# A change to a kernel

A Trainium2 kernel in Tile for eight cores. Each change is traced through the code before it is run; then its result is given, and at the end why.

## The inputs

From the reference program:

~~~python
kernel_name = 'mk_conv_preact_d2_conv_nchw128_3c73a5'
~~~

The reference program's inputs, by name, type and shape, before any split over the cores:

~~~text
x: bfloat16 [8, 128, 256, 256]
L0_conv_theta_s: bfloat16 [128, 2]
L0_conv_w_dw: bfloat16 [128]
L0_conv_w_pw: bfloat16 [128, 128]
L1_conv_w_c1: bfloat16 [128, 512]
L1_conv_b_c1: bfloat16 [128]
L1_conv_bn1_g: bfloat16 [128]
L1_conv_bn1_b: bfloat16 [128]
L1_conv_dw_w: bfloat16 [128, 1, 3, 3]
L1_conv_dw_b: bfloat16 [128]
L1_conv_gn_g: bfloat16 [128]
L1_conv_gn_b: bfloat16 [128]
L1_conv_pw1_w: bfloat16 [128, 128]
L1_conv_pw1_b: bfloat16 [128]
L1_conv_pw2_w: bfloat16 [128, 128]
L1_conv_pw2_b: bfloat16 [128]
L1_conv_w_c2: bfloat16 [512, 128]
L1_conv_b_c2: bfloat16 [512]
L1_conv_bn2_g: bfloat16 [512]
L1_conv_bn2_b: bfloat16 [512]
~~~

## The kernel

This version passes the check below. Parts that the changes do not touch are left out, as marked.

~~~python
import numpy as np
import concourse.bass as bass
from concourse import mybir
from concourse.libnrt import (
    PhysicalAddress,
    get_dma_mask_from_physical,
    logical_to_physical_core_id,
)
f32 = mybir.dt.float32
bf = mybir.dt.bfloat16
A = mybir.ActivationFunctionType
ALU = mybir.AluOpType
ET = mybir.EngineType
PSUM = bass.MemoryType.PSUM
GROUPS = [list(range(8))]
NBLK = 32
HW = 65536
CH = 8192
def input_shard_spec():
    return {"x": (("core_a", "core_b", "hbm"), None, None, None)}
def _consts():
    c = np.arange(128)
    sel = np.zeros((128, 4, 128), np.float32)
    for g in range(4):
        for m in range(128):
            sel[32 * g + m % 32, g, m] = 1.0
    e32 = (c[:, None] % 32 == np.arange(32)[None, :]).astype(np.float32)
    g4 = (c[:, None] // 4 == c[None, :] // 4).astype(np.float32) / 4.0
    return sel.reshape(128, 512), e32, g4, np.eye(128, dtype=np.float32)
def kernel(tc, ins, outs):
    nc = tc.nc
    V, S, T, PL = nc.vector, nc.scalar, nc.tensor, nc.gpsimd
# ... lines 33 to 35 left out
    def cload(tile, arr, name):
        t = nc.inline_tensor(np.ascontiguousarray(arr, dtype=np.float32), name=name)
        nc.gpsimd.dma_start(tile, t[:, :])
    with tc.tile_pool(name="const", bufs=1) as cp, tc.tile_pool(name="big", bufs=1) as bp:
        B = bp.tile([128, NBLK, 2048], bf, name="B")
        ident = cp.tile([128, 128], bf, name="ident")
        ph = cp.tile([128, 128], bf, name="ph")
        mh = cp.tile([128, 128], bf, name="mh")
        g4 = cp.tile([128, 128], f32, name="g4")
        ones = cp.tile([128, 128], f32, name="ones")
        pw2T = cp.tile([128, 128], bf, name="pw2T")
        c2f = cp.tile([128, 4, 128], f32, name="c2f")
        c2b = cp.tile([128, 4, 128], bf, name="c2b")
        wc2 = cp.tile([128, 4, 128], bf, name="wc2")
        Wg1 = cp.tile([128, 4, 128], bf, name="Wg1")
        W1s = cp.tile([128, 4, 128], bf, name="W1s")
        D2 = cp.tile([128, 9, 32], bf, name="D2")
        vec = cp.tile([128, 96], f32, name="vec")
        vused = [0]
        def nv(n=1):
            a = vused[0]
            vused[0] += n
            assert vused[0] <= 96
            return vec[:, a : a + n]
        def rstd_of(var, eps):
            r = nv()
            V.tensor_scalar(r, var, eps, None, op0=ALU.add)
            PL.tensor_tensor(r, r, mhalf[:, 0:1], op=ALU.pow)
            return r
        mhalf = nv(4)
        V.memset(mhalf, -0.5)
        dbq = nv(4)
        A12 = nv(2)
        A3 = nv()
        bn1g, bn1b = nv(), nv()
        bn2g, bn2b = nv(4), nv(4)
        with tc.tile_pool(name="early", bufs=1) as ep, tc.tile_pool(name="stream", bufs=3) as sp, tc.tile_pool(
            name="psA", bufs=2, space=PSUM
        ) as pp:
            def pspair():
                return pp.tile([128, 2, 512], f32, name="ppair", tag="ppair", bufs=4)
            def two():
                a, b = pspair(), pspair()
                return (a, b), (lambda i: (a, b)[i // 2][:, i % 2, :])
            sel = ep.tile([128, 4, 128], f32, name="sel")
            selb = ep.tile([128, 4, 128], bf, name="selb")
            e32 = ep.tile([128, 32], bf, name="e32")
            D = ep.tile([128, 2, 2, 32], bf, name="D")
            DL = ep.tile([128, 2, 32], bf, name="DL")
            DR = ep.tile([128, 2, 32], bf, name="DR")
            cb = ep.tile([128, 1], mybir.dt.int32, name="cb")
            idf = ep.tile([128, 16], f32, name="idf")
            idx = ep.tile([128, 16], mybir.dt.int32, name="idx")
            ms = ep.tile([128, 4], f32, name="ms")
            wt = ep.tile([128, 4], f32, name="wt")
            W0wd = ep.tile([128, 128], f32, name="W0wd")
            Wp = ep.tile([128, 4, 128], f32, name="Wp")
            W0s = ep.tile([128, 128], bf, name="W0s")
            Wq = ep.tile([128, 4, 128], bf, name="Wq")
            stx = ep.tile([128, 128, 6], f32, name="stx")
            raw = ep.tile([128, 128 * 8], bf, name="raw")
            svec = ep.tile([128, 64], bf, name="svec")
            sv = ep.tile([128, 64], f32, name="sv")
            th = svec[:, 0:2]
            nc.sync.dma_start(th, ins["L0_conv_theta_s"][:, :])
            PL.iota(cb[:], pattern=[[0, 1]], base=0, channel_multiplier=HW)
            V.tensor_scalar(ms[:, 0:2], th, 0.0, None, op0=ALU.is_gt)
            V.tensor_scalar(ms[:, 2:4], ms[:, 0:2], -1.0, 1.0, op0=ALU.mult, op1=ALU.add)
            my, mx = ms[:, 0:1], ms[:, 1:2]
            base = idf[:, 14:15]
            own = idf[:, 15:16]
            V.tensor_copy(own, cb[:])
            V.scalar_tensor_tensor(base, my, -256.0, own, op0=ALU.mult, op1=ALU.add)
            V.tensor_tensor(base, base, mx, op=ALU.subtract)
            V.tensor_scalar(idf[:, 0:1], base, 257.0, None, op0=ALU.add)
            for k in range(1, 8):
                V.tensor_scalar(idf[:, k : k + 1], base, float(k * CH), None, op0=ALU.add)
            V.tensor_copy(idx[:, 0:8], idf[:, 0:8])
            case = ep.tile([128, 4], f32, name="case")
            for i in range(4):
                a_, b_ = ms[:, 2 - 2 * (i // 2) : 3 - 2 * (i // 2)], ms[:, 3 - 2 * (i % 2) : 4 - 2 * (i % 2)]
                V.tensor_tensor(case[:, i : i + 1], a_, b_, op=ALU.mult)
            FL = ep.tile([128, 514], bf, name="FL")
            xch = ins["x"][:, :, :, :].rearrange("n c h w -> (n c) (h w)")
            def ends(dst, f):
                V.memset(FL[:, 257 * f : 257 * f + 257], 0.0)
                nc.sync.dma_start(FL[:, 257 - 257 * f : 514 - 257 * f], xch[:, (HW - 257) * f : (HW - 257) * f + 257])
                for i in range(4):
                    o = 257 - 256 * (i // 2) - i % 2
                    sl, cs = FL[:, o : o + 257], case[:, i : i + 1]
                    if i == 0:
                        V.tensor_scalar(dst, sl, cs, None, op0=ALU.mult)
                    else:
                        V.scalar_tensor_tensor(dst, sl, cs, dst, op0=ALU.mult, op1=ALU.add)
            xflat = ins["x"][:, :, :, :].rearrange("n c h w -> (n c h w)").rearrange("(e u) -> e u", u=1)
            def gather(dst, i):
                PL.indirect_dma_start(
                    dst,
                    None,
                    xflat,
                    bass.IndirectOffsetOnAxis(ap=idx[:, i : i + 1], axis=0),
                    oob_is_err=False,
                )
            chunks = []
            def load_chunk(k):
                xc = sp.tile([128, 8456], bf, name="xc", tag="xc")
                if k == 0:
                    gather(xc[:, 257 : CH + 257], 0)
                    ends(xc[:, 0:257], 0)
                elif k == 7:
                    gather(xc[:, 0:CH], 7)
                    ends(xc[:, CH : CH + 257], 1)
                    V.memset(xc[:, CH + 257 : CH + 258], 0.0)
                else:
                    gather(xc[:, 0 : CH + 257], k)
                return xc
            cload(e32[:], e32_np, "ce32")
            OH = ep.tile([128, 8, 64], bf, name="OH")
            cload(OH[:].rearrange("p a b -> p (a b)"), np.repeat(np.eye(128, 8), 64, axis=1), "coh")
            chunks.append(load_chunk(0))
            chunks.append(load_chunk(1))
            def vload(col, name, n=1):
                src = ins[name]
                if n == 1:
                    nc.scalar.dma_start(svec[:, col : col + 1], src[:].rearrange("(c u) -> c u", u=1))
                else:
                    nc.scalar.dma_start(svec[:, col : col + n], src[:].rearrange("(b c) -> c b", c=128))
# ... lines 163 to 182 left out
            ncol = dwc + 9
            cload(ident[:], id_np, "cid")
            cload(ph[:], id_np * 0.5, "cph")
            cload(mh[:], id_np * -0.5, "cmh")
            cload(sel[:].rearrange("p a b -> p (a b)"), sel_np, "csel")
            cload(g4[:], g4_np, "cg4")
            V.tensor_copy(selb[:], sel[:])
            V.memset(ones[:], 1.0 / 512.0)
            rw = lambda i, n=1: raw[:, 128 * i : 128 * (i + n)]
            nc.scalar.dma_start(rw(0), ins["L0_conv_w_pw"][:, :])
            nc.scalar.dma_start(rw(1, 4), ins["L1_conv_w_c1"][:, :])
            nc.scalar.dma_start(rw(5), ins["L1_conv_pw1_w"][:, :])
            nc.scalar.dma_start(rw(6), ins["L1_conv_pw2_w"][:, :])
            nc.scalar.dma_start(wc2[:], ins["L1_conv_w_c2"][:, :].rearrange("(b p) c -> p b c", p=128))
            tc.keep_in_program_order(V.tensor_copy(sv[:, 0:2], svec[:, 0:2]))
            tc.keep_in_program_order(V.tensor_copy(sv[:, 2:ncol], svec[:, 2:ncol]))
            def vv(nm):
                c0, n = vc[nm]
                return sv[:, c0 : c0 + n]
            wyx = ep.tile([128, 2, 3], f32, name="wyx")
            tmp6 = ep.tile([128, 2, 3], f32, name="tmp6")
            for k in range(3):
                V.tensor_scalar(wyx[:, :, k], sv[:, 0:2], -1.0, float(-(k - 1)), op0=ALU.mult, op1=ALU.add)
            V.tensor_scalar(tmp6[:], wyx[:], -1.0, None, op0=ALU.mult)
            V.tensor_tensor(wyx[:], wyx[:], tmp6[:], op=ALU.max)
            V.tensor_scalar(wyx[:], wyx[:], -1.0, 1.0, op0=ALU.mult, op1=ALU.add)
            V.tensor_scalar(wyx[:], wyx[:], 0.0, None, op0=ALU.max)
            tap = ep.tile([128, 9], f32, name="tap")
            for ky in range(3):
                V.tensor_scalar(tap[:, 3 * ky : 3 * ky + 3], wyx[:, 1, :], wyx[:, 0, ky : ky + 1], None, op0=ALU.mult)
            V.tensor_tensor(wt[:, 2:4], ms[:, 0:2], sv[:, 0:2], op=ALU.subtract)
            V.tensor_scalar(wt[:, 0:2], wt[:, 2:4], -1.0, 1.0, op0=ALU.mult, op1=ALU.add)
            for dy in range(2):
                for dx in range(2):
                    V.tensor_scalar(
                        D[:, dy, dx, :], e32[:], wt[:, 2 * dy : 2 * dy + 1], wt[:, 2 * dx + 1 : 2 * dx + 2],
                        op0=ALU.mult, op1=ALU.mult,
                    )
                V.tensor_scalar(DL[:, dy, :], D[:, dy, 0, :], ms[:, 3:4], None, op0=ALU.mult)
                V.tensor_scalar(DR[:, dy, :], D[:, dy, 1, :], ms[:, 1:2], None, op0=ALU.mult)
            for k in range(8):
                xc = chunks[k]
                for j in range(4):
                    b = 4 * k + j
                    pss, pq = two()
                    for n4 in range(4):
                        for g in range(4):
                            for q in range(4):
                                dy, dx = n4 % 2, (n4 // 2) ^ (q == 0)
                                c0 = 1 if (q == 0 and dx == 0) else 0
                                c1 = 63 if (q == 3 and dx == 1) else 64
                                o = 256 * (8 * j + dy) + dx
                                T.matmul(
                                    pq(g)[32 * q : 32 * q + 32].rearrange("p (r c) -> p r c", c=64)[:, :, c0:c1],
                                    D[32 * g : 32 * g + 32, dy, dx, :],
                                    xc[32 * g : 32 * g + 32, o : o + 2048].rearrange("p (r c) -> p r c", c=256)[
                                        :, :, 64 * q + c0 : 64 * q + c1
                                    ],
                                    start=(n4 == 0),
                                    stop=(n4 == 3),
                                    tile_position=(32 * g, 32 * q),
                                )
                    for r in range(4):
                        V.bn_stats(stx[:, 4 * b + r, :], xc[:, 2048 * j + 512 * r : 2048 * j + 512 * r + 512])
                    for h in range(2):
                        S.activation(
                            B[:, b, 1024 * h : 1024 * h + 1024], pss[h][:].rearrange("p a b -> p (a b)"), A.Identity
                        )
                pss, pq = two()
                for dy in range(2):
                    for g in range(4):
                        for q, W_, off in ((0, DL, 0), (3, DR, 256)):
                            o = 256 * dy + off
                            T.matmul(
                                pq(g)[32 * q : 32 * q + 32, 0:32],
                                W_[32 * g : 32 * g + 32, dy, :],
                                xc[32 * g : 32 * g + 32, o : o + 31 * 256 + 1 : 256],
                                start=(dy == 0),
                                stop=(dy == 1),
                                tile_position=(32 * g, 32 * q),
                            )
                Bk = B[:, 4 * k : 4 * k + 4, :].rearrange("p n (g r c) -> p g n r c", g=4, c=64)
                for q, cc_ in ((0, 0), (3, 63)):
                    for g in range(4):
                        v = Bk[32 * q : 32 * q + 32, g, :, :, cc_]
                        V.tensor_tensor(
                            v, v, pq(g)[32 * q : 32 * q + 32, 0:32].rearrange("p (n r) -> p n r", n=4), op=ALU.add
                        )
                if k == 7:
                    tst = ep.tile([128, 6], f32, name="tst")
                    V.bn_stats(tst[:], xc[:, CH : CH + 258])
                if k + 2 < 8:
                    chunks.append(load_chunk(k + 2))
                if k == 1:
                    pt, pt2 = pspair(), pspair()
                    T.matmul(pt[:, 0, 0:128], rw(0), ident[:], start=True, stop=True)
                    for i in range(4):
                        T.matmul(pt[:, 1, 128 * i : 128 * i + 128], rw(1 + i), ident[:], start=True, stop=True)
                    T.matmul(pt[:, 0, 128:256], rw(5), ident[:], start=True, stop=True)
                    T.matmul(pt[:, 0, 256:384], rw(6), ident[:], start=True, stop=True)
                    for i in range(4):
                        T.matmul(pt2[:, 0, 128 * i : 128 * i + 128], wc2[:, i, :], ident[:], start=True, stop=True)
                    V.tensor_scalar(W0wd[:], pt[:, 0, 0:128], vv("L0_conv_w_dw"), None, op0=ALU.mult)
                    V.tensor_copy(pw2T[:], pt[:, 0, 256:384])
                    V.tensor_copy(c2f[:].rearrange("p a b -> p (a b)"), pt2[:, 0, :])
                    V.tensor_copy(c2b[:].rearrange("p a b -> p (a b)"), pt2[:, 0, :])
                    band = ep.tile([128, 4, 128], f32, name="band")
                    V.tensor_copy(band[:].rearrange("p a b -> p (a b)"), pt[:, 1, :])
                    hs = ep.tile([128, 4, 128], f32, name="hs")
                    for i, (u, w, o) in enumerate(
                        [(0, 1, ALU.add), (2, 3, ALU.add), (0, 1, ALU.subtract), (2, 3, ALU.subtract)]
                    ):
                        V.tensor_tensor(hs[:, i, :], band[:, u, :], band[:, w, :], op=o)
                    V.tensor_tensor(Wp[:, 0, :], hs[:, 0, :], hs[:, 1, :], op=ALU.add)
                    V.tensor_tensor(Wp[:, 1, :], hs[:, 0, :], hs[:, 1, :], op=ALU.subtract)
                    V.tensor_tensor(Wp[:, 2, :], hs[:, 2, :], hs[:, 3, :], op=ALU.add)
                    V.tensor_tensor(Wp[:, 3, :], hs[:, 2, :], hs[:, 3, :], op=ALU.subtract)
                    V.tensor_scalar(Wp[:], Wp[:], 0.5, None, op0=ALU.mult)
                    pw1T = ep.tile([128, 128], f32, name="pw1T")
                    V.tensor_copy(pw1T[:], pt[:, 0, 128:256])
                    w1r = ep.tile([128, 128], bf, name="w1r")
                    V.tensor_scalar(w1r[:], pw1T[:], vv("L1_conv_gn_g"), None, op0=ALU.mult)
                    w1rf = ep.tile([128, 128], f32, name="w1rf")
                    V.tensor_copy(w1rf[:], w1r[:])
                    rhs2 = ep.tile([128, 2], f32, name="rhs2")
# ... lines 308 to 326 left out
            def group_stats(mean, var, eps):
                me = nv(2)
                V.tensor_copy(me[:, 0:1], mean)
                V.scalar_tensor_tensor(me[:, 1:2], mean, mean, var, op0=ALU.mult, op1=ALU.add)
                pg = pspair()
                T.matmul(pg[:, 0, 0:2], g4[:], me, start=True, stop=True)
                gm = nv(3)
                V.tensor_copy(gm[:, 0:2], pg[:, 0, 0:2])
                V.scalar_tensor_tensor(gm[:, 2:3], gm[:, 0:1], gm[:, 0:1], gm[:, 1:2], op0=ALU.mult, op1=ALU.subtract)
                V.tensor_scalar(gm[:, 2:3], gm[:, 2:3], -1.0, 0.0, op0=ALU.mult, op1=ALU.max)
                return gm[:, 0:1], rstd_of(gm[:, 2:3], eps)
            def hilo(mean):
                hl = ep.tile([128, 2], bf, name="hl")
                V.tensor_copy(hl[:, 0:1], mean)
                V.tensor_tensor(hl[:, 1:2], mean, hl[:, 0:1], op=ALU.subtract)
                return hl
# ... lines 343 to 360 left out
            V.tensor_reduce(nb0, pw[:, 1, 0:2], axis=mybir.AxisListType.X, op=ALU.add)
            bias0 = nv()
            V.tensor_scalar(bias0, nb0, -1.0, None, op0=ALU.mult)
            ed = ep.tile([128, 8], f32, name="ed")
            mt = mu1
            for i, (ax, k) in enumerate([(0, 0), (0, 2), (1, 0), (1, 2)]):
                V.tensor_scalar(ed[:, i : i + 1], wyx[:, ax, k : k + 1], mt, None, op0=ALU.mult)
            for i, (ky, kx) in enumerate([(0, 0), (0, 2), (2, 0), (2, 2)]):
                V.tensor_scalar(ed[:, 4 + i : 5 + i], tap[:, 3 * ky + kx : 3 * ky + kx + 1], mt, -1.0, op0=ALU.mult, op1=ALU.mult)
            edb = ep.tile([128, 8], bf, name="edb")
            V.tensor_copy(edb[:], ed[:])
            pe = pspair()
            T.matmul(pe[0:8, 0, 0:128], edb[:], W0s[:], start=True, stop=True)
            EO = ep.tile([128, 128], bf, name="EO")
            V.memset(EO[:], 0.0)
            V.tensor_copy(EO[0:8, :], pe[0:8, 0, 0:128])
            def edge(dst, j, n):
                T.matmul(dst, EO[:], OH[:, j, 0:n], start=False, stop=False)
            for k in range(8):
                xr = sp.tile([128, 8456], bf, name="xc", tag="xc")[:, 0:8192].rearrange("p (r c) -> p r c", c=256)
                for j in range(4):
                    nc.sync.dma_start(xr[:, 8 * j : 8 * j + 8, :], xin[:, 32 * k + 8 * j : 32 * k + 8 * j + 8, :])
                for j in range(4):
                    b = 4 * k + j
                    pss, pq = two()
                    for g in range(4):
                        for q in range(4):
                            T.matmul(
                                pq(q),
                                Wq[32 * q : 32 * q + 32, g, :],
                                B[32 * q : 32 * q + 32, b, 512 * g : 512 * g + 512],
                                start=(g == 0),
                                stop=False,
                                tile_position=(32 * q, 0),
                            )
                    edge(pq(0)[:, 0:512:64], 2, 8)
                    edge(pq(3)[:, 63:512:64], 3, 8)
                    for bb, o_, je, jl, jr in ((0, 0, 0, 4, 5), (NBLK - 1, 448, 1, 6, 7)):
                        if b == bb:
                            for q in range(4):
                                edge(pq(q)[:, o_ : o_ + 64], je, 64)
                            edge(pq(0)[:, o_ : o_ + 1], jl, 1)
                            edge(pq(3)[:, o_ + 63 : o_ + 64], jr, 1)
                    for q in range(4):
                        T.matmul(
                            pq(q),
                            ident[:],
                            xr[:, 8 * j : 8 * j + 8, 64 * q : 64 * q + 64],
                            start=False,
                            stop=True,
                        )
                    for h in range(2):
                        for q in (2 * h, 2 * h + 1):
                            V.bn_stats(stx[:, 4 * b + q, :], pq(q))
                        S.activation(
                            B[:, b, :].rearrange("p (r q c) -> p q r c", q=4, c=64)[:, 2 * h : 2 * h + 2],
                            pss[h][:].rearrange("p q (r c) -> p q r c", c=64),
                            A.Identity,
                            bias=bias0,
                        )
            mv2 = nv(2)
            V.bn_aggr(mv2, stx[:].rearrange("p a b -> p (a b)"))
            V.tensor_tensor(mv2[:, 0:1], mv2[:, 0:1], bias0, op=ALU.add)
            mu2, r2 = group_stats(mv2[:, 0:1], mv2[:, 1:2], 1e-5)
            V.tensor_scalar(W1s[:], Wp[:], r2, None, op0=ALU.mult)
            hl2 = hilo(mu2)
            pk = pspair()
            for p in range(4):
                T.matmul(pk[:, 0, 0:2], W1s[:, p, :], hl2[:], start=(p == 0), stop=(p == 3))
            kneg = nv()
            V.tensor_reduce(kneg, pk[:, 0, 0:2], axis=mybir.AxisListType.X, op=ALU.add)
        with tc.tile_pool(name="late", bufs=1) as lp:
            G = lp.tile([128, 8, 2048], bf, name="G")
            sth = lp.tile([128, 32, 6], f32, name="sth")
            every1 = lp.tile([128, 8, 2], f32, name="every1")
            mine1 = lp.tile([128, 2], f32, name="mine1")
            every2 = lp.tile([128, 8, 8], f32, name="every2")
            mine2 = lp.tile([128, 8], f32, name="mine2")
            with tc.tile_pool(name="hp", bufs=1) as hp:
                H = hp.tile([128, 130, 130], bf, name="H")
# ... lines 441 to 444 left out
                def hint(k):
                    return H[:, 1 + 16 * k : 17 + 16 * k, 1:129]
                with tc.tile_pool(name="psB", bufs=2, space=PSUM) as pp:
                    def pspair():
                        return pp.tile([128, 2, 512], f32, name="ppair2", tag="ppair2", bufs=4)
                    def two():
                        a, b = pspair(), pspair()
                        return (a, b), (lambda i: (a, b)[i // 2][:, i % 2, :])
                    for k in range(8):
                        pss, pq = two()
                        for j in range(4):
                            blk = B[:, 4 * k + j, :].rearrange("p (r a w d) -> p a d r w", a=2, d=2, w=128)
                            for p in range(4):
                                T.matmul(
                                    pq(j),
                                    W1s[:, p, :],
                                    blk[:, p // 2, p % 2, :, :],
                                    start=(p == 0),
                                    stop=(p == 3),
                                )
                            V.bn_stats(sth[:, 4 * k + j, :], pq(j))
                            if j % 2:
                                S.activation(
                                    hint(k)[:, 8 * (j // 2) : 8 * (j // 2) + 8, :],
                                    pss[j // 2][:].rearrange("p j (r w) -> p (j r) w", w=128),
                                    A.Identity,
                                )
                    mv3 = nv(2)
                    V.bn_aggr(mv3, sth[:].rearrange("p a b -> p (a b)"))
                    V.tensor_tensor(mine1[:, 0:1], mv3[:, 0:1], kneg, op=ALU.subtract)
                    V.scalar_tensor_tensor(
                        mine1[:, 1:2], mine1[:, 0:1], mine1[:, 0:1], mv3[:, 1:2], op0=ALU.mult, op1=ALU.add
                    )
                    with tc.collective(replica_groups=GROUPS, shared_outs=[every1[:]], sems=1) as cc:
                        inc = cc.remote_dma_broadcast_einops(
                            every1[:], mine1[:], remote_sem=cc.sems[0], repeat="R p f -> S p R f"
                        )
                        cc.wait_inc(cc.sems[0], inc, acquire=[every1[:]])
                    tot = nv(2)
                    V.tensor_reduce(tot, every1[:].rearrange("p r f -> p f r"), axis=mybir.AxisListType.X, op=ALU.add)
                    V.tensor_scalar(tot, tot, 0.125, None, op0=ALU.mult)
                    vr = nv()
                    V.scalar_tensor_tensor(vr, tot[:, 0:1], tot[:, 0:1], tot[:, 1:2], op0=ALU.mult, op1=ALU.subtract)
                    V.tensor_scalar(vr, vr, -1.0, 0.0, op0=ALU.mult, op1=ALU.max)
                    rb1 = rstd_of(vr, 1e-5)
                    sc1, bi1 = nv(), nv()
                    V.tensor_tensor(sc1, rb1, bn1g, op=ALU.mult)
                    V.tensor_tensor(bi1, tot[:, 0:1], kneg, op=ALU.add)
                    V.tensor_tensor(bi1, bi1, sc1, op=ALU.mult)
                    V.tensor_tensor(bi1, bn1b, bi1, op=ALU.subtract)
                    for k in range(8):
                        S.activation(hint(k), hint(k), A.Gelu, scale=sc1, bias=bi1)
                    sto = sth[:].rearrange("p (g k) s -> p g k s", g=4)
                    for k in range(8):
                        pss, pq = two()
                        for n9, t9 in enumerate([4, 0, 1, 2, 3, 5, 6, 7, 8]):
                            dy, dx = t9 // 3, t9 % 3
                            for g in range(4):
# ... lines 503 to 538 left out
                with tc.tile_pool(name="psC", bufs=1, space=PSUM) as pc, tc.tile_pool(name="ttp", bufs=1) as ttp:
                    TT = [ttp.tile([128, 4, 130], bf, name=f"TT{i}") for i in range(3)]
                    for t_ in TT:
                        V.memset(t_[:, :, 128:129], 1.0)
                    gram = pc.tile([128, 512], f32, name="gram")
                    def pw1(k):
                        pss = [pc.tile([128, 2, 512], f32, name="pw", tag="pw", bufs=2) for _ in range(2)]
# ... lines 546 to 564 left out
                    def gram_one():
                        nt, tt = lag.pop(0)
                        for i in range(4):
                            T.matmul(
                                gram[:, 0:129],
                                tt[:, i, 0:128],
                                tt[:, i, 0:129],
                                start=(nt == 0 and i == 0),
                                stop=(nt == 31 and i == 3),
                            )
                    pw1(0)
                    for k in range(8):
                        if k < 7:
                            pw1(k + 1)
                        for m in range(4):
                            nt = 4 * k + m
                            pt = pc.tile([128, 4, 128], f32, name="pt", tag="pt", bufs=3)
# ... lines 582 to 592 left out
                    gsb = ttp.tile([128, 129], f32, name="gsb")
                    V.tensor_scalar(gsb[:], gram[:, 0:129], 1.0 / 16384.0, None, op0=ALU.mult)
                    pbs = [pc.tile([128, 2, 512], f32, name="pw", tag="pw", bufs=2) for _ in range(2)]
# ... lines 596 to 614 left out
                    for k in range(8):
                        for h in range(2):
                            pz = pc.tile([128, 2, 512], f32, name="pw", tag="pw", bufs=2)
# ... lines 618 to 646 left out
            with tc.tile_pool(name="fin", bufs=1) as fp, tc.tile_pool(name="psD", bufs=1, space=PSUM) as pd:
                ring = fp.tile([128, 7, 2048], bf, name="ring")
                U = [fp.tile([128, 512], bf, name=f"U{i}") for i in range(4)]
                SG = {(0, 0): "++++", (0, 1): "++--", (1, 0): "+-+-", (1, 1): "+--+"}
                for b in range(NBLK):
                    rhs = G[:, b // 4, 512 * (b % 4) : 512 * (b % 4) + 512]
                    for i in range(4):
                        pz = pd.tile([128, 512], f32, name=f"pc{i}", tag=f"pc{i}")
                        T.matmul(pz[:], c2b[:, i, :], rhs, start=True, stop=True)
                        S.activation(U[i][:], pz[:], A.Gelu, scale=sc2[:, i : i + 1], bias=bi2[:, i : i + 1])
                    blk = B[:, b, :].rearrange("p (r a w d) -> p a d r w", a=2, d=2, w=128)
                    for a in range(2):
                        po = pd.tile([128, 2, 512], f32, name=f"po{a}", tag=f"po{a}")
                        for d in range(2):
                            T.matmul(po[:, d, :], ident[:], blk[:, a, d, :, :], start=True, stop=False)
                            for i in range(4):
                                m = ph if SG[(a, d)][i] == "+" else mh
                                T.matmul(po[:, d, :], m[:], U[i][:], start=False, stop=(i == 3))
                        V.tensor_copy(blk[:, a, :, :, :], po[:].rearrange("p d (r w) -> p d r w", w=128))
                o = out[:, :, :, :].rearrange("r c h w -> r c (h w)")
                with tc.collective(replica_groups=GROUPS, shared_outs=[ring[:]], sems=9) as cc:
                    for arm in tc.SwitchCoreId([ET.Pool, ET.SP], n=256):
                        par = arm.node_id_4 & 1
                        me = arm.logical % 8
                        base = arm.logical % 128 - me
                        def phys(r):
                            return logical_to_physical_core_id(base + r, par, trn_type="TRN2")
                        if me == 0:
                            for b in range(NBLK):
                                for r in range(1, 8):
                                    m = get_dma_mask_from_physical(phys(r), phys(0))
                                    cc.wait_inc(cc.sems[r], bin(m).count("1"), acquire=[ring[:, r - 1, :]])
                                    tc.keep_in_program_order(
                                        nc.sync.dma_start(o[r, :, 2048 * b : 2048 * b + 2048], ring[:, r - 1, :])
                                    )
                                    if b < NBLK - 1:
                                        pa = PhysicalAddress.from_phys(phys(r))
                                        m2 = get_dma_mask_from_physical(phys(0), phys(r))
# ... lines 685 to 694 left out
                        else:
                            pa = PhysicalAddress.from_phys(phys(0))
                            m = get_dma_mask_from_physical(phys(me), phys(0))
                            for b in range(NBLK):
                                if b:
                                    cc.wait_inc(cc.sems[8], 1, block_collective=True)
                                cc.remote_dma(
                                    ring[:, me - 1, :],
# ... lines 703 to 709 left out
~~~

## The check

Each version is built for the chip and then run in the instruction-level simulator with its race detector on. The run must end, and the outputs must be finite and agree with the reference within bounds. A version can fail by a data race, a semaphore race, a deadlock, NaN or inf, wrong values, a read of memory that it has not written, or a refusal by the build. The simulator fills memory that was never written with NaN and refuses most reads of bytes that still belong to an earlier tile. Tile gives a tile its slot at its first write; tiles of one tag take their slots in the order in which the code first writes them, while other ready work may be reordered; a deadlock over slots is found when the kernel is built.

## Change 1, to the kernel above

~~~diff
--- before.py
+++ after.py
@@ -50,12 +50,12 @@
         Wg1 = cp.tile([128, 4, 128], bf, name="Wg1")
         W1s = cp.tile([128, 4, 128], bf, name="W1s")
         D2 = cp.tile([128, 9, 32], bf, name="D2")
-        vec = cp.tile([128, 96], f32, name="vec")
+        vec = cp.tile([128, 112], f32, name="vec")
         vused = [0]
         def nv(n=1):
             a = vused[0]
             vused[0] += n
-            assert vused[0] <= 96
+            assert vused[0] <= 112
             return vec[:, a : a + n]
         def rstd_of(var, eps):
             r = nv()
@@ -110,7 +110,8 @@
             V.tensor_scalar(idf[:, 0:1], base, 257.0, None, op0=ALU.add)
             for k in range(1, 8):
                 V.tensor_scalar(idf[:, k : k + 1], base, float(k * CH), None, op0=ALU.add)
-            V.tensor_copy(idx[:, 0:8], idf[:, 0:8])
+            V.tensor_scalar(idf[:, 8:9], base, 257.0 + CH // 2, None, op0=ALU.add)
+            tc.keep_in_program_order(V.tensor_copy(idx[:, 0:9], idf[:, 0:9]))
             case = ep.tile([128, 4], f32, name="case")
             for i in range(4):
                 a_, b_ = ms[:, 2 - 2 * (i // 2) : 3 - 2 * (i // 2)], ms[:, 3 - 2 * (i % 2) : 4 - 2 * (i % 2)]
@@ -140,7 +141,8 @@
             def load_chunk(k):
                 xc = sp.tile([128, 8456], bf, name="xc", tag="xc")
                 if k == 0:
-                    gather(xc[:, 257 : CH + 257], 0)
+                    gather(xc[:, 257 : 257 + CH // 2], 0)
+                    gather(xc[:, 257 + CH // 2 : CH + 257], 8)
                     ends(xc[:, 0:257], 0)
                 elif k == 7:
                     gather(xc[:, 0:CH], 7)
@@ -186,8 +188,6 @@
             cload(mh[:], id_np * -0.5, "cmh")
             cload(sel[:].rearrange("p a b -> p (a b)"), sel_np, "csel")
             cload(g4[:], g4_np, "cg4")
-            V.tensor_copy(selb[:], sel[:])
-            V.memset(ones[:], 1.0 / 512.0)
             rw = lambda i, n=1: raw[:, 128 * i : 128 * (i + n)]
             nc.scalar.dma_start(rw(0), ins["L0_conv_w_pw"][:, :])
             nc.scalar.dma_start(rw(1, 4), ins["L1_conv_w_c1"][:, :])
@@ -196,6 +196,8 @@
             nc.scalar.dma_start(wc2[:], ins["L1_conv_w_c2"][:, :].rearrange("(b p) c -> p b c", p=128))
             tc.keep_in_program_order(V.tensor_copy(sv[:, 0:2], svec[:, 0:2]))
             tc.keep_in_program_order(V.tensor_copy(sv[:, 2:ncol], svec[:, 2:ncol]))
+            tc.keep_in_program_order(V.tensor_copy(selb[:], sel[:]))
+            V.memset(ones[:], 1.0 / 512.0)
             def vv(nm):
                 c0, n = vc[nm]
                 return sv[:, c0 : c0 + n]
@@ -232,41 +234,27 @@
                                 c0 = 1 if (q == 0 and dx == 0) else 0
                                 c1 = 63 if (q == 3 and dx == 1) else 64
                                 o = 256 * (8 * j + dy) + dx
-                                T.matmul(
-                                    pq(g)[32 * q : 32 * q + 32].rearrange("p (r c) -> p r c", c=64)[:, :, c0:c1],
-                                    D[32 * g : 32 * g + 32, dy, dx, :],
-                                    xc[32 * g : 32 * g + 32, o : o + 2048].rearrange("p (r c) -> p r c", c=256)[
-                                        :, :, 64 * q + c0 : 64 * q + c1
-                                    ],
-                                    start=(n4 == 0),
-                                    stop=(n4 == 3),
-                                    tile_position=(32 * g, 32 * q),
-                                )
+                                pv = pq(g)[32 * q : 32 * q + 32].rearrange("p (r c) -> p r c", c=64)
+                                xv = xc[32 * g : 32 * g + 32, o : o + 2048].rearrange("p (r c) -> p r c", c=256)
+                                parts = [(D[:, dy, dx, :], c0, c1)]
+                                if c0:
+                                    parts.append((DL[:, dy, :], 0, 1))
+                                if c1 < 64:
+                                    parts.append((DR[:, dy, :], 63, 64))
+                                for i_, (W_, e0, e1) in enumerate(parts):
+                                    T.matmul(
+                                        pv[:, :, e0:e1],
+                                        W_[32 * g : 32 * g + 32],
+                                        xv[:, :, 64 * q + e0 : 64 * q + e1],
+                                        start=(n4 == 0),
+                                        stop=(n4 == 3 and i_ == len(parts) - 1),
+                                        tile_position=(32 * g, 32 * q),
+                                    )
                     for r in range(4):
                         V.bn_stats(stx[:, 4 * b + r, :], xc[:, 2048 * j + 512 * r : 2048 * j + 512 * r + 512])
                     for h in range(2):
                         S.activation(
                             B[:, b, 1024 * h : 1024 * h + 1024], pss[h][:].rearrange("p a b -> p (a b)"), A.Identity
-                        )
-                pss, pq = two()
-                for dy in range(2):
-                    for g in range(4):
-                        for q, W_, off in ((0, DL, 0), (3, DR, 256)):
-                            o = 256 * dy + off
-                            T.matmul(
-                                pq(g)[32 * q : 32 * q + 32, 0:32],
-                                W_[32 * g : 32 * g + 32, dy, :],
-                                xc[32 * g : 32 * g + 32, o : o + 31 * 256 + 1 : 256],
-                                start=(dy == 0),
-                                stop=(dy == 1),
-                                tile_position=(32 * g, 32 * q),
-                            )
-                Bk = B[:, 4 * k : 4 * k + 4, :].rearrange("p n (g r c) -> p g n r c", g=4, c=64)
-                for q, cc_ in ((0, 0), (3, 63)):
-                    for g in range(4):
-                        v = Bk[32 * q : 32 * q + 32, g, :, :, cc_]
-                        V.tensor_tensor(
-                            v, v, pq(g)[32 * q : 32 * q + 32, 0:32].rearrange("p (n r) -> p n r", n=4), op=ALU.add
                         )
                 if k == 7:
                     tst = ep.tile([128, 6], f32, name="tst")
@@ -274,18 +262,14 @@
                 if k + 2 < 8:
                     chunks.append(load_chunk(k + 2))
                 if k == 1:
-                    pt, pt2 = pspair(), pspair()
+                    pt = pspair()
                     T.matmul(pt[:, 0, 0:128], rw(0), ident[:], start=True, stop=True)
                     for i in range(4):
                         T.matmul(pt[:, 1, 128 * i : 128 * i + 128], rw(1 + i), ident[:], start=True, stop=True)
                     T.matmul(pt[:, 0, 128:256], rw(5), ident[:], start=True, stop=True)
                     T.matmul(pt[:, 0, 256:384], rw(6), ident[:], start=True, stop=True)
-                    for i in range(4):
-                        T.matmul(pt2[:, 0, 128 * i : 128 * i + 128], wc2[:, i, :], ident[:], start=True, stop=True)
                     V.tensor_scalar(W0wd[:], pt[:, 0, 0:128], vv("L0_conv_w_dw"), None, op0=ALU.mult)
                     V.tensor_copy(pw2T[:], pt[:, 0, 256:384])
-                    V.tensor_copy(c2f[:].rearrange("p a b -> p (a b)"), pt2[:, 0, :])
-                    V.tensor_copy(c2b[:].rearrange("p a b -> p (a b)"), pt2[:, 0, :])
                     band = ep.tile([128, 4, 128], f32, name="band")
                     V.tensor_copy(band[:].rearrange("p a b -> p (a b)"), pt[:, 1, :])
                     hs = ep.tile([128, 4, 128], f32, name="hs")
@@ -376,6 +360,9 @@
             V.tensor_copy(EO[0:8, :], pe[0:8, 0, 0:128])
             def edge(dst, j, n):
                 T.matmul(dst, EO[:], OH[:, j, 0:n], start=False, stop=False)
+            sm = ep.tile([128, 48], f32, name="sm")
+            sq = ep.tile([128, 24], f32, name="sq")
+            ns = nq = ne = 0
             for k in range(8):
                 xr = sp.tile([128, 8456], bf, name="xc", tag="xc")[:, 0:8192].rearrange("p (r c) -> p r c", c=256)
                 for j in range(4):
@@ -401,29 +388,54 @@
                                 edge(pq(q)[:, o_ : o_ + 64], je, 64)
                             edge(pq(0)[:, o_ : o_ + 1], jl, 1)
                             edge(pq(3)[:, o_ + 63 : o_ + 64], jr, 1)
-                    for q in range(4):
-                        T.matmul(
-                            pq(q),
-                            ident[:],
-                            xr[:, 8 * j : 8 * j + 8, 64 * q : 64 * q + 64],
-                            start=False,
-                            stop=True,
+                    kind = "CECECECD"[b % 8]
+                    xb = xr[:, 8 * j : 8 * j + 8, :]
+                    xq = xb.rearrange("p r (q c) -> p q r c", q=4)
+                    Bq = B[:, b, :].rearrange("p (r q c) -> p q r c", q=4, c=64)
+                    if kind != "C":
+                        for q in range(4):
+                            T.matmul(pq(q), ident[:], xb[:, :, 64 * q : 64 * q + 64], start=False, stop=True)
+                    for h in range(2):
+                        pr = pss[h][:].rearrange("p q (r c) -> p q r c", c=64)
+                        dst = Bq[:, 2 * h : 2 * h + 2]
+                        if kind == "C":
+                            V.scalar_tensor_tensor(
+                                dst, pr, 1.0, xq[:, 2 * h : 2 * h + 2], op0=ALU.mult, op1=ALU.add,
+                                accum_out=sm[:, ns : ns + 1],
+                            )
+                            ns += 1
+                        elif kind == "D":
+                            S.activation(dst, pr, A.Identity, accum_out=sm[:, ns : ns + 1])
+                            ns += 1
+                        else:
+                            S.activation(dst, pr, A.Identity)
+                    if kind == "E":
+                        for r in range(4):
+                            V.bn_stats(stx[:, ne, :], B[:, b, 512 * r : 512 * r + 512])
+                            ne += 1
+                    else:
+                        S.activation(
+                            xb.rearrange("p a b -> p (a b)"), B[:, b, :], A.Square, accum_out=sq[:, nq : nq + 1]
                         )
-                    for h in range(2):
-                        for q in (2 * h, 2 * h + 1):
-                            V.bn_stats(stx[:, 4 * b + q, :], pq(q))
-                        S.activation(
-                            B[:, b, :].rearrange("p (r q c) -> p q r c", q=4, c=64)[:, 2 * h : 2 * h + 2],
-                            pss[h][:].rearrange("p q (r c) -> p q r c", c=64),
-                            A.Identity,
-                            bias=bias0,
-                        )
-            mv2 = nv(2)
-            V.bn_aggr(mv2, stx[:].rearrange("p a b -> p (a b)"))
+                        nq += 1
+            me2 = nv(2)
+            V.bn_aggr(me2, stx[:, 0:ne, :].rearrange("p a b -> p (a b)"))
+            V.scalar_tensor_tensor(me2[:, 1:2], me2[:, 0:1], me2[:, 0:1], me2[:, 1:2], op0=ALU.mult, op1=ALU.add)
+            V.tensor_scalar(me2, me2, ne * 512.0 / HW, None, op0=ALU.mult)
+            ss = nv(2)
+            V.tensor_reduce(ss[:, 0:1], sm[:, 0:ns], axis=mybir.AxisListType.X, op=ALU.add)
+            V.tensor_reduce(ss[:, 1:2], sq[:, 0:nq], axis=mybir.AxisListType.X, op=ALU.add)
+            V.scalar_tensor_tensor(me2, ss, 1.0 / HW, me2, op0=ALU.mult, op1=ALU.add)
+            mv2 = nv(3)
+            V.tensor_copy(mv2[:, 0:1], me2[:, 0:1])
+            V.tensor_tensor(mv2[:, 2:3], mv2[:, 0:1], mv2[:, 0:1], op=ALU.mult)
+            V.tensor_tensor(mv2[:, 1:2], me2[:, 1:2], mv2[:, 2:3], op=ALU.subtract)
             V.tensor_tensor(mv2[:, 0:1], mv2[:, 0:1], bias0, op=ALU.add)
             mu2, r2 = group_stats(mv2[:, 0:1], mv2[:, 1:2], 1e-5)
             V.tensor_scalar(W1s[:], Wp[:], r2, None, op0=ALU.mult)
-            hl2 = hilo(mu2)
+            mb2 = nv()
+            V.tensor_tensor(mb2, mu2, bias0, op=ALU.subtract)
+            hl2 = hilo(mb2)
             pk = pspair()
             for p in range(4):
                 T.matmul(pk[:, 0, 0:2], W1s[:, p, :], hl2[:], start=(p == 0), stop=(p == 3))
@@ -469,6 +481,9 @@
                                     pss[j // 2][:].rearrange("p j (r w) -> p (j r) w", w=128),
                                     A.Identity,
                                 )
+                    pt2 = pspair()
+                    for i in range(4):
+                        T.matmul(pt2[:, 0, 128 * i : 128 * i + 128], wc2[:, i, :], ident[:], start=True, stop=True)
                     mv3 = nv(2)
                     V.bn_aggr(mv3, sth[:].rearrange("p a b -> p (a b)"))
                     V.tensor_tensor(mine1[:, 0:1], mv3[:, 0:1], kneg, op=ALU.subtract)
@@ -480,6 +495,8 @@
                             every1[:], mine1[:], remote_sem=cc.sems[0], repeat="R p f -> S p R f"
                         )
                         cc.wait_inc(cc.sems[0], inc, acquire=[every1[:]])
+                    V.tensor_copy(c2f[:].rearrange("p a b -> p (a b)"), pt2[:, 0, :])
+                    V.tensor_copy(c2b[:].rearrange("p a b -> p (a b)"), pt2[:, 0, :])
                     tot = nv(2)
                     V.tensor_reduce(tot, every1[:].rearrange("p r f -> p f r"), axis=mybir.AxisListType.X, op=ALU.add)
                     V.tensor_scalar(tot, tot, 0.125, None, op0=ALU.mult)
@@ -662,7 +679,9 @@
                             for i in range(4):
                                 m = ph if SG[(a, d)][i] == "+" else mh
                                 T.matmul(po[:, d, :], m[:], U[i][:], start=False, stop=(i == 3))
-                        V.tensor_copy(blk[:, a, :, :, :], po[:].rearrange("p d (r w) -> p d r w", w=128))
+                        V.tensor_scalar(
+                            blk[:, a, :, :, :], po[:].rearrange("p d (r w) -> p d r w", w=128), bias0, None, op0=ALU.add
+                        )
                 o = out[:, :, :, :].rearrange("r c h w -> r c (h w)")
                 with tc.collective(replica_groups=GROUPS, shared_outs=[ring[:]], sems=9) as cc:
                     for arm in tc.SwitchCoreId([ET.Pool, ET.SP], n=256):
~~~

### Trace

1. Hunks in order:
 - `vec` and its assert go from 96 to 112.
 - `idf` and `idx` gain column 8, and the `idx` copy is kept in program order.
 - Chunk 0's gather becomes two of 4096 elements.
 - The `selb` copy and `ones` memset move below the `sv` copies.
 - Edge columns join the main accumulation group. The separate edge pass (one `ppair` pair per k) and its adds into `B` go.
 - `pt2` leaves `k == 1`.
 - `sm` [128,48] and `sq` [128,24] appear.
 - The second loop gets kinds C, E and D without `bias0`, and the statistics are rebuilt.
 - `hilo` takes `mu2 - bias0`.
 - `pt2` reappears in psB (tag `ppair2`), copied out after the first collective.
 - The last evacuation adds `bias0`.

2. Gather. Index 0 is `base + 257` and fills `xc[257:4353]`. Index 8 is `base + 257 + 4096` and fills `xc[4353:8449]`. Together these equal the old 8192-element run. `own` reaches 127*65536, below 2^24, so fp32 holds the index exactly. `idf` column 8 lies clear of 14 and 15. `idx[:, 0:9]` is written before `gather(..., 8)`. The halves are disjoint from each other and from `xc[0:257]`.

3. Moved `selb` and `ones`. Between the old and new places the printed lines only define `rw`, issue scalar DMAs and make the two `sv` copies, so no reader is overtaken. Can the order block? `sv` waits for DMAs on the scalar queue; `selb` waits for the `csel` load on the Pool queue. Neither load needs `selb`, and the chunk 0 and 1 gathers ahead of it need only the earlier `idx`. No cycle.

4. Edge accumulation: can a narrow matmul clear the bank with `start`? At n4=0, q=0 has dx = 0^1 = 1, so c0=0 and c1=64; q=3 has dx=0, so c1=64. `parts` has one entry and the starting matmul is full width. At n4=1 the same holds. At n4=2, q=0 has dx=0, giving columns 1:64 with `D` and 0:1 with `DL`; q=3 has dx=1, giving 0:63 with `D` and 63:64 with `DR`. Both have `start=False` onto columns written at n4=0. At n4=3 the stop falls on the last part. The Trainium skill says under "PSUM — Partial Sum Buffer" that a first matmul clears the bank for the quadrants it writes and later ones add where bits are set; q owns quadrant 32q, so the four groups in one bank stay independent. Each g has its own bank, `pq(g)`, so row tiles never share one.

5. Edge addresses. For q=3, dx=1, column 255 reads 256*(8j+dy)+256 plus rows, as the old `off = 256` did. For q=0, column 0 reads 256*(8j+dy), as `off = 0` did. The largest slice end is 256*25+1+2048 = 8449, within 8456. `DL` and `DR` are written before the loop. The removed adds wrote only `B`; their contribution now reaches it through the one activation. Closed.

6. Second loop, counts. "CECECECD" over 32 blocks gives C 16, E 12, D 4. `ns` = 2*20 = 40 of 48; `nq` = 20 of 24; `ne` = 48 of 128. Columns beyond those are never read: `sm[:, 0:ns]`, `sq[:, 0:nq]`, `stx[:, 0:ne]`.

7. Block b=0, kind C. Wq matmuls and edges fill pq; no identity matmul and no `stop` follows. Does the read need a closed group? The same skill page says `last_mm` has no observable effect and a synchronised read of a partial sum is allowed. The VectorE op has one PSUM input `pr` and one SBUF input `xq`, each [128,2,8,64], matching `dst`, so the single-PSUM-input rule holds. It adds x, which the identity matmul did. `accum_out` is fp32.

8. Then `A.Square` reads `B[:, b, :]` and writes `xb` as scratch. Its earlier readers, the two vector ops, are tracked as write-after-read. Other j use other rows of `xr`. The next load into that slot waits for the tile's release. For b=7 (D), identity matmuls read `xb` first, also tracked. For b=1 (E), `bn_stats` reads four 512-element slices of `B` after both activations. At b=31 (D) the extra edges run before identity closes the group.

9. Statistics. `bn_aggr` covers 48*512 = 24576 elements; the factor 24576/65536 = 0.375 scales mean and mean square. The other 20*2048 = 40960 elements enter as sums over HW; 24576+40960 = 65536. Variance is E[x²]-mean², then `bias0` is added to the mean. `mv2` column 2 is written before its read.

10. Missing bias in `B`. psB computes W1s·B without bias, and `kneg` is W1s·(mu2-bias0) summed over the same four p, so `mv3 - kneg` is the same centred mean. `bi1` uses `tot + kneg`, the raw mean. At the end identity copies `B`, and `bias0` is added per pixel. `bias0` lives in `vec`, in the const pool, so it is still valid. Whether left-out lines read `B` cannot be seen. Values agree.

11. `pt2` in psB. `wc2` and `ident` are const-pool tiles loaded earlier. It takes one of four `ppair2` slots and frees it after the `c2f` and `c2b` copies, which need no later pair. The next `two()` can therefore obtain slots. The copies precede the printed reader of `c2b`; the first `c2f` reader is not printed.

12. Space. Growth is 64 B in `vec`, 192 in `sm`, 96 in `sq`. In the early phase the printed tiles sum to B 131072, stream 3*16912 = 50736, const 9216, early 21312: 212336 of about 212992 B before padding. This is narrow, and left-out lines may hold tiles, so the total cannot be formed. The six added `vec` columns keep the count at or below 102 of 112.

13. `sm` and `sq` are not cleared. Is an accumulator output added to old bytes? The skill describes a sum along the free dimension, not a read of the destination; each column is written once.

14. Weighing: no certain fault follows from the printed lines. The residual risks are the narrow SBUF margin and the unclosed C groups. The riskiest new access is the in-group edge matmul at n4=2, closed by `start=(n4 == 0)` with full-width parts at n4=0. The forecast is a pass.

Verdict before the run: it passes the check (chance of passing: 72 in 100).

### Result

The version was refused by the build.

~~~text
AssertionError: scalar_tensor_tensor: in1 lowers to [[8456, 128], [64, 2], [256, 8], [1, 64]], which has 3 free dimensions of more than one element; the compiler back end takes at most two besides the partition dimension (contiguous dimensions merge: slice or rearrange the operand so that they do, or issue one scalar_tensor_tensor per outer index) (the compiler back end: "ScalarTensorTensor instruction requires 2D or 3D inputs")
~~~

## Why change 1 failed

Another version passed the same check. Against the failing version (the hunks that bear on the fault; one other is left out):

~~~diff
--- before.py
+++ after.py
@@ -360,7 +360,7 @@
             V.tensor_copy(EO[0:8, :], pe[0:8, 0, 0:128])
             def edge(dst, j, n):
                 T.matmul(dst, EO[:], OH[:, j, 0:n], start=False, stop=False)
-            sm = ep.tile([128, 48], f32, name="sm")
+            sm = ep.tile([128, 80], f32, name="sm")
             sq = ep.tile([128, 24], f32, name="sq")
             ns = nq = ne = 0
             for k in range(8):
@@ -399,11 +400,12 @@
                         pr = pss[h][:].rearrange("p q (r c) -> p q r c", c=64)
                         dst = Bq[:, 2 * h : 2 * h + 2]
                         if kind == "C":
-                            V.scalar_tensor_tensor(
-                                dst, pr, 1.0, xq[:, 2 * h : 2 * h + 2], op0=ALU.mult, op1=ALU.add,
-                                accum_out=sm[:, ns : ns + 1],
-                            )
-                            ns += 1
+                            for q in (2 * h, 2 * h + 1):
+                                V.scalar_tensor_tensor(
+                                    Bq[:, q], pr[:, q % 2], 1.0, xq[:, q], op0=ALU.mult, op1=ALU.add,
+                                    accum_out=sm[:, ns : ns + 1],
+                                )
+                                ns += 1
                         elif kind == "D":
                             S.activation(dst, pr, A.Identity, accum_out=sm[:, ns : ns + 1])
                             ns += 1
~~~

The build stopped at the kind "C" branch: `V.scalar_tensor_tensor(dst, pr, 1.0, xq[:, 2 * h : 2 * h + 2], ...)`. `xq` views eight rows of the 256-column `xr` as `p q r c`, so a slice of two q has steps 64 (q), 256 (r) and 1 (c) with counts 2, 8 and 64. That is the message's `[64, 2], [256, 8], [1, 64]`. Going inwards, 64 x 1 is not 256 and 8 x 256 is not 64, so nothing merges and three free dimensions remain. The message allows two besides the partition for this instruction; that rule comes from the message. Block b=0 is kind "C", so the first trip already meets it.

`dst` has the same three-dimensional form, with row 2048 per block. `pr` merges, because its q, r and c are contiguous in the pair.

The repair issues one operation per q: `Bq[:, q], pr[:, q % 2], 1.0, xq[:, q]`. Each strided operand is then `[256, 8], [1, 64]`, two free dimensions. Sums now take a column per q: 16*4 + 4*2 = 72, hence `sm` grows from 48 to 80. This removes the cause. The one hunk left out is marked as not bearing on the fault.

On a chip. The build refuses this version, so no program exists and nothing reaches a chip.

The trace in hindsight. Step 7 went wrong. It wrote the shapes as [128,2,8,64] "matching `dst`" and checked only shape agreement and the single PSUM input. It never worked out the steps of `xq[:, 2 * h : 2 * h + 2]`, nor asked how many free dimensions `scalar_tensor_tensor` accepts. The printed `rearrange("p r (q c) -> p q r c", q=4)` over 256-column rows gives 64, 256, 1, which visibly cannot merge. The old code passed this q-r-c form of `B` only to `S.activation`, and the identity matmul took x one q at a time, so the changed instruction was the thing to question. Step 14 instead called the edge matmul at n4=2 the riskiest new access, left this operand out of its residual risks, and so its forecast of a pass was wrong.

Step 7 also closed the unstopped "C" groups with the chip's `last_mm` rule. That does not settle what a checker does with them, and whether that form would be refused was not run, since the build stopped first. Step 12 named a narrow space margin; the passing version enlarges `sm` by another 128 bytes per partition and builds.

To carry over. When a change moves a permuted, multi-dimensional view into `scalar_tensor_tensor`, write out each operand's steps and counts, merge the contiguous ones, and check that at most two free dimensions remain.
